# A change to a kernel

A Trainium2 kernel in raw Bass. Each change is traced through the code before it is run; then its result is given, and at the end why.

## The inputs

From the reference program:

~~~python
kernel_name = 'mk_gps_d1_gnn_r8_44b1e4'
~~~

The reference program's inputs, by name, type and shape:

~~~text
x: float32 [1250, 512]
src: int32 [40000]
dst: int32 [40000]
edge_attr_20: float32 [40000, 20]
edge_attr_3: float32 [40000, 3]
edge_weight: float32 [40000]
L0_gnn_W_in2f_s: float32 [128, 128]
L0_gnn_W_in2f_v: float32 [128, 128]
L0_gnn_Wf1: float32 [20, 128]
L0_gnn_bf1: float32 [128]
L0_gnn_Wf2: float32 [128, 768]
L0_gnn_bf2: float32 [768]
L0_gnn_W1_s: float32 [256, 128]
L0_gnn_W1_v: float32 [256, 128]
L0_gnn_W2_s: float32 [128, 128]
L0_gnn_W2_v: float32 [128, 128]
L0_mix_Wq: float32 [512, 512]
L0_mix_Wk: float32 [512, 512]
L0_mix_Wv: float32 [512, 512]
L0_mix_Wo: float32 [512, 512]
L0_mix_bo: float32 [512]
L0_ffn_Ins_tk: float32 [1, 16, 512]
L0_ffn_gate_w: float32 [512, 8]
L0_ffn_expert_w: float32 [8, 512, 512]
L0_ffn_expert_b: float32 [8, 512]
L0_ffn_gamma_w: float32 [8, 512]
L0_ffn_beta_w: float32 [8, 512, 512]
L0_ffn_rmod_w: float32 [512, 8]
~~~

## The kernel

This version passes the check below. Parts that the changes do not touch are left out, as marked.

~~~python
from contextlib import ExitStack
import numpy as np
import concourse.bass as bass
from concourse import mybir
F32 = mybir.dt.float32
F32R = mybir.dt.float32r
BF16 = mybir.dt.bfloat16
I32 = mybir.dt.int32
ALU = mybir.AluOpType
ACT = mybir.ActivationFunctionType
AX_X = mybir.AxisListType.X
ds = bass.ds
P = 128
GROUP = 512
TPQ = GROUP // P
QPI = 4
STEP = 4
RING = 4
EPS = 1e-5
def upto(i, per, j):
    return i * per + (j + 1)
def whole(i, s, n):
    return i * (QPI * n) + (s + 1) * n
def real(count):
    return not isinstance(count, int) or count >= 1
def gps_layer(nc, x, src, dst, edge_attr_20, edge_attr_3, edge_weight, W_in2f_s, W_in2f_v, Wf1, bf1, Wf2, bf2,
              W1_s, W1_v, W2_s, W2_v, Wq, Wk, Wv, Wo, bo, Ins_tk, gate_w, expert_w, expert_b, gamma_w, beta_w,
              rmod_w, out):
    N, D = x.shape
    E, R = edge_attr_20.shape
    C = W_in2f_s.shape[0]
    KD = D // P
    NB = 10
    NT = N // NB
    HEADS, DH = 8, 64
    X8, OUT = expert_w.shape[0], expert_w.shape[2]
    NI = Ins_tk.shape[1]
    GROUPS = (E + NB * (GROUP - 1)) // GROUP
    GROUPS = -(-GROUPS // QPI) * QPI
    NCOL = GROUPS * TPQ
    FULL = E // P
    REM = E - FULL * P
    RC1 = FULL + 1
    SPARE = NCOL - FULL
    REC = 4 * C + 8
    COLS = RING * STEP
    STEPS = -(-RC1 // STEP)
    LOOPED = STEPS * STEP
    MSG = 8 * C
    Y0 = float(1.0 / np.sqrt(4.0 * np.pi))
    assert NB * NT == N and NT <= P and C == P and RC1 <= LOOPED <= NCOL and REM % 32 == 0 and OUT == D
    rec_dram = nc.dram_tensor("edge_records", [NCOL * P, REC], F32, kind="Internal").ap()
    tab_dram = nc.dram_tensor("node_table", [N, 4 * C], F32, kind="Internal").ap()
    ctx = ExitStack()
    with ctx:
        def sb(name, shape, dt=F32):
            return ctx.enter_context(nc.sbuf_tensor(name, shape, dt))
        def sem(name):
            return ctx.enter_context(nc.semaphore(name))
        def sems(name, n):
            return [sem(f"{name}{k}") for k in range(n)]
        PS = ctx.enter_context(nc.psum_tensor("PS", [P, 8, 512], F32))
        X = sb("X", [P, NB, D])
# ... lines 64 to 95 left out
        ints = sb("ints", [P, 16], I32)
        goff = sb("goff", [P, GROUPS], I32)
        half = sb("half", [P, 1])
        bb = sb("bb", [P, D])
        WE_SLOTS = 3
# ... lines 101 to 103 left out
        RR = sb("RR", [P, r2_words + r1_words])
        R2, R1 = RR[:, 0:r2_words], RR[:, r2_words:r2_words + r1_words]
        at = [0]
        def r2(words):
            a = at[0]
            at[0] += words
            assert at[0] <= r2_words
            return R2[:, a:a + words]
# ... lines 112 to 133 left out
        def rounded(name, word, shape, base=r1_base):
            return nc.alloc_sbuf_tensor_at(name, shape, F32R, offset=base + 4 * word)
        fT = rounded("fT", fT_at, [P, 2, 512], r2_base)
        class Carve:
            def __init__(self, start=0):
                self.at = start
            def __call__(self, words):
                a = self.at
                self.at += words
                assert self.at <= r1_words, self.at
                return R1[:, a:a + words]
        c1 = Carve()
        wqkv = c1(3 * KD * D).rearrange("p (w k n) -> p w k n", w=3, k=KD)
        KN = c1(NB * D).rearrange("p (t n) -> p t n", t=NB)
        VN = c1(NB * D).rearrange("p (t n) -> p t n", t=NB)
        QT = c1(KD * NB * NT).rearrange("p (t k n) -> p t k n", t=NB, k=KD)
        wo = c1(KD * D).rearrange("p (k n) -> p k n", k=KD)
        c1_late = c1.at
        XN = c1(2 * D).rearrange("p (s n) -> p s n", s=2)
        XT = c1(2 * KD * NT).rearrange("p (s k n) -> p s k n", s=2, k=KD)
        TAB = c1(2 * D).rearrange("p (s n) -> p s n", s=2)
        QW = c1(D)
        wsv = c1(2 * C).rearrange("p (w n) -> p w n", w=2)
        MO = wqkv[:, 0, :, :]
# ... lines 158 to 160 left out
        ZW, ZPAD = 96, 104
# ... lines 162 to 176 left out
        ST = c2(COLS * REC).rearrange("p (s r) -> p s r", r=REC)
# ... lines 178 to 185 left out
        RBS, GBS, MBS, OHS, PSS = 6, 5, 2, 3, 4
        GROWS, MROWS = 5, 7
        c3 = [r2_words + acc_at]
        def below(words):
            c3[0] -= words
            assert c3[0] >= 0
            return RR[:, c3[0]:c3[0] + words]
        GB = below(GBS * TPQ * GROWS * C).rearrange("p (s t k n) -> p s t k n", s=GBS, t=TPQ, k=GROWS)
        RB = below(RBS * TPQ * REC).rearrange("p (s t r) -> p s t r", s=RBS, t=TPQ)
        OH = below(OHS * TPQ * P).rearrange("p (s t n) -> p s t n", s=OHS, t=TPQ)
        MB = below(MBS * TPQ * MROWS * C).rearrange("p (s t k n) -> p s t k n", s=MBS, t=TPQ, k=MROWS)
        c4 = Carve()
        AT = c4(2 * 8 * P).rearrange("p (s k n) -> p s k n", s=2, k=8)
        S1 = c4(2 * 4 * P).rearrange("p (s k n) -> p s k n", s=2, k=4)
        sz = c4(2 * P).rearrange("p (s n) -> p s n", s=2)
        XF = c4(2 * D).rearrange("p (s n) -> p s n", s=2)
# ... lines 202 to 211 left out
        c4(2 * KD * X8)
        we_high = rounded("expert_w_high", c4.at, [P, 2, KD, OUT])
        we_low = rounded("expert_w_low", c4.at + 2 * KD * OUT, [P, 2, KD, OUT])
        c4(4 * KD * OUT)
        assert c4.at <= acc_at
# ... lines 217 to 278 left out
        onehot, d_ready = sem("onehot_ready"), sem("message_d")
        summed, flushed = sem("tile_summed"), sem("group_added")
        we_in = sems("expert_w_in", WE_SLOTS)
        we_split_h, we_split_l = sem("expert_w_high_ready"), sem("expert_w_low_ready")
        gate_h, gate_l = sem("gate_high_ready"), sem("gate_low_ready")
        aT_psum, aT_ready = sem("sumsT_psum"), sem("sumsT_ready")
# ... lines 285 to 293 left out
        comb_ready, combT_psum, combT_ready, bias_psum = (sem("combine_ready"), sem("combineT_psum"),
                                                          sem("combineT_ready"), sem("expert_bias_psum"))
        eo_psum, eo_used = sem("expert_psum"), sem("expert_used")
        bias_added = sem("expert_bias_added")
        o_out = sem("output_stored")
# ... lines 299 to 301 left out
        XF_SPREAD = NB - 3
        def xf_bank(t):
            return 7 if t < XF_SPREAD else (0, 1, 7)[t - XF_SPREAD]
        MO_STEP = 1
        MI_STEP = MO_STEP + KD
        GAM_STEP = MI_STEP + 1
        Y_STEP = GAM_STEP + 1
        BETA_STEP = Y_STEP + KD * NB
        BETA_PER = 2
        BB_STEP = BETA_STEP + X8 * KD // BETA_PER
        ZERO_STEP = BB_STEP + 1
        GOFF_STEP = GAM_STEP + 3
        ZERO_PARTS = 10
        assert ZERO_STEP + ZERO_PARTS <= STEPS
        def landed(c):
            return 16 * STEP * len(range(c, STEPS, RING))
        def exists(i, c):
            return not isinstance(i, int) or RING * i + c < STEPS
        def columns_of(i, c):
            first = (i * RING + c) * STEP
            return slice(first, first + STEP) if isinstance(i, int) else ds(first, STEP)
        @block.sync
        def _(sp):
# ... lines 325 to 361 left out
            rv = rec_dram.rearrange("(g p t) r -> g p (t r)", p=P, t=TPQ)
            for q in range(GROUPS):
                if q >= RBS:
                    sp.wait_ge(onehot, (q - RBS + 1) * TPQ)
# ... lines 366 to 370 left out
            sp.wait_ge(onehot, NCOL)
            sp.wait_ge(d_ready, GROUPS)
            sp.wait_ge(pc_ready, NCOL)
            sp.wait_ge(b_ready, GROUPS)
            sp.wait_ge(summed, NCOL)
            for e in range(X8):
                if e >= WE_SLOTS:
                    sp.wait_ge(we_split_l, e - WE_SLOTS + 1)
                sp.dma_start(we[:, e % WE_SLOTS], expert_w[e].rearrange("(k p) n -> p k n", p=P))\
                    .then_inc(we_in[e % WE_SLOTS], 16)
# ... lines 381 to 388 left out
        def _(pool):
            steps = [0]
            def step(ins):
                steps[0] += 1
                ins.then_inc(pool_step, 1)
                pool.wait_ge(pool_step, steps[0])
# ... lines 395 to 421 left out
            g.iota(kd[:, :], pattern=[[P, SPARE]], base=-REM, channel_multiplier=1,
                   allow_small_or_imprecise_dtypes=True)
            g.iota(goff[:, :], pattern=[[1, GROUPS]], base=0, channel_multiplier=0).then_inc(consts, 1)
            pool.wait_ge(edge_zero, 2)
            g.dma_start(rcut[:, 0:FULL], edge_weight[0:P * FULL].rearrange("(p c) -> p c", p=P)).then_inc(rcut_in, 16)
# ... lines 427 to 448 left out
            def scatter(i, c):
                for j in range(c * STEP, (c + 1) * STEP):
                    if j % STEP == 0:
                        pool.wait_ge(w_act, upto(i, RING, c))
                    else:
                        pool.wait_ge(w_dve, upto(i, RING * (STEP - 1), c * (STEP - 1) + j % STEP - 1))
                    pool.wait_ge(staged, upto(i, RING, c))
                    pool.sem_inc(indirect_turn, 1)
                    place = bass.IndirectOffsetOnAxis(ap=idxst[:, j:j + 1], axis=0)
                    g.indirect_dma_start(out=rec_dram, out_offset=place,
                                         in_=ST[:, j, :], in_offset=None).then_inc(scattered[c], 16)
            for m in range(STEPS):
                scatter(m // RING, m % RING)
            for q in range(GROUPS):
                pool.wait_ge(rec_in[q % RBS], 16 * (q // RBS + 1))
                if q >= GBS:
# ... lines 465 to 486 left out
        def _(act):
            a = nc.scalar
            def std_of(ts, part):
                act.wait_ge(var_ready, part + 1)
                a.activation(rstd[0:NT, ts], var_eps[0:NT, ts], ACT.Sqrt).then_inc(std_ready, 1)
            def evac_xT(t):
                act.wait_ge(xT_psum, t + 1)
                if t >= 2:
                    act.wait_ge(v_psum, t - 1)
                a.activation(XT[:, t % 2, :, :].rearrange("p k n -> p (k n)"), PS[:, t % 2, 0:KD * NT], ACT.Copy)\
                    .then_inc(xT_ready, 1)
# ... lines 498 to 532 left out
            def radial(i, c):
                m = i * RING + c
                act.wait_ge(f_used, m + 1)
                if real(m - 1):
                    act.wait_ge(z_psum, m - 1)
                a.activation(fT[:, c % 2, :], PS[:, 0, :], ACT.Copy).then_inc(fT_ready, 1)
            def log_part(i, c):
                m = i * RING + c
                h = c % 2
                act.wait_ge(z_psum, m + 1)
                if real(m - 1):
                    act.wait_ge(h_ready, m - 1)
                a.activation(tz[:, h, :], PS[:, 1 + h, :], ACT.Abs).then_inc(log_stage, 1)
                act.wait_ge(log_stage, m * 3 + 1)
                a.activation(tz[:, h, :], tz[:, h, :], ACT.Exp, scale=-1.0).then_inc(log_stage, 1)
                act.wait_ge(log_stage, m * 3 + 2)
                a.activation(tz[:, h, :], tz[:, h, :], ACT.Ln, bias=half[:, 0:1], scale=0.5).then_inc(log_stage, 1)
            def high(i, c):
                m = i * RING + c
                act.wait_ge(h_ready, m + 1)
                if real((m - 1) * STEP):
                    act.wait_ge(w_psum, (m - 1) * STEP)
                a.activation(h_high[:, c % 2, :], hT[:, c % 2, :], ACT.Copy).then_inc(hh_ready, 1)
            def first_column(i, c):
                m = i * RING + c
                act.wait_ge(w_psum, m * STEP + 1)
                act.wait_ge(staged, m + 1)
                a.activation(ST[:, c * STEP, 0:4 * C], PS[:, 3, :], ACT.Copy).then_inc(w_act, 1)
            def filters(i, c):
                if exists(i, c + 1):
                    high(i, c + 1)
                first_column(i, c)
                if exists(i, c + 3):
                    log_part(i, c + 3)
                if exists(i, c + 4):
                    radial(i, c + 4)
# ... lines 569 to 578 left out
            def direction_products(q):
                act.wait_ge(g_ready, q + 1)
                for t in range(TPQ):
                    if q >= MBS:
                        act.wait_ge(summed, (q - MBS) * TPQ + t + 1)
                    for k in range(3):
                        last = a.activation(MB[:, q % MBS, t, k:k + 5:4, :], GB[:, q % GBS, t, 0:k + 3:k + 2, :],
                                            ACT.Copy, scale=RB[:, q % RBS, t, 4 * C + k:4 * C + k + 1])
                    last.then_inc(pc_ready, 1)
            for q in range(GROUPS):
                direction_products(q)
            def evac_sums(t):
                act.wait_ge(aT_psum, t + 1)
                if t >= 2:
                    act.wait_ge(sv_psum, t - 1)
                for b in range(2):
                    last = a.activation(AT[:, t % 2, 4 * b:4 * b + 4, 0:NT],
                                        PS[:, 4 * (t % 2) + b, 0:4 * NT].rearrange("p (k n) -> p k n", n=NT), ACT.Copy)
                last.then_inc(aT_ready, 1)
            def ssp_part(t):
                h = t % 2
                act.wait_ge(sv_psum, t + 1)
                if t >= 2:
                    act.wait_ge(g_psum, t - 1)
                a.activation(sz[:, h, 0:NT], PS[:, 4 * h + 2, 0:NT], ACT.Abs).then_inc(s_abs, 1)
                a.activation(S1[:, h, 1:4, 0:NT], PS[:, 4 * h + 2, NT:4 * NT].rearrange("p (k n) -> p k n", n=NT),
                             ACT.Copy).then_inc(v1_ready, 1)
                act.wait_ge(s_abs, 2 * t + 1)
                a.activation(sz[:, h, 0:NT], sz[:, h, 0:NT], ACT.Exp, scale=-1.0).then_inc(s_abs, 1)
                act.wait_ge(s_abs, 2 * t + 2)
                a.activation(sz[:, h, 0:NT], sz[:, h, 0:NT], ACT.Ln, bias=half[:, 0:1], scale=0.5).then_inc(s_ln, 1)
            def split_high(e):
                act.wait_ge(we_in[e % WE_SLOTS], 16 * (e // WE_SLOTS + 1))
                if e >= 2:
                    act.wait_ge(eo_psum, (e - 1) * NB)
                a.activation(we_high[:, e % 2, :, :], we[:, e % WE_SLOTS, :, :], ACT.Copy).then_inc(we_split_h, 1)
            def inverse_std(t):
                act.wait_ge(var2_ready, t + 1)
                a.activation(rstd[0:NT, t:t + 1], var_eps[0:NT, t:t + 1], ACT.Ln).then_inc(std2_step, 1)
                act.wait_ge(std2_step, t + 1)
                a.activation(rstd[0:NT, t:t + 1], rstd[0:NT, t:t + 1], ACT.Exp, scale=-0.5).then_inc(std2_ready, 1)
            def xT_high_part(t):
                act.wait_ge(xfT_psum, t + 1)
                a.activation(xT_high[:, :, t * NT:(t + 1) * NT],
                             PS[:, xf_bank(t), 0:KD * NT].rearrange("p (k n) -> p k n", k=KD),
                             ACT.Copy).then_inc(xT_h, 1)
# ... lines 625 to 653 left out
        def _(dve):
            v = nc.vector
            steps = [0]
            def step(ins):
                steps[0] += 1
                ins.then_inc(dve_step, 1)
                dve.wait_ge(dve_step, steps[0])
            def statistics(ts, part):
                dve.wait_ge(x_in[part], 32)
                for t in ts:
                    last = v.bn_stats(stats[0:NT, t, :], X[0:NT, t, :])
                step(last)
                for t in ts:
                    last = v.bn_aggr(aggr[0:NT, t, :], stats[0:NT, t, :])
                step(last)
                cols = slice(ts[0], ts[-1] + 1)
                v.tensor_scalar(var_eps[0:NT, cols], aggr[0:NT, cols, 1], EPS, None, ALU.add).then_inc(var_ready, 1)
                step(v.tensor_copy(mean[0:NT, cols], aggr[0:NT, cols, 0]))
            def inverse_root(ts, part):
                cols = slice(ts[0], ts[-1] + 1)
                dve.wait_ge(std_ready, part + 1)
                step(v.reciprocal(rstd[0:NT, cols], rstd[0:NT, cols]))
            def normal(t):
                if t >= 2:
                    dve.wait_ge(xT_psum, t - 1)
                v.tensor_scalar(XN[0:NT, t % 2, :], X[0:NT, t, :], mean[0:NT, t:t + 1], rstd[0:NT, t:t + 1],
                                ALU.subtract, ALU.mult).then_inc(xn_ready, 1)
# ... lines 681 to 713 left out
            def receiving_blocks():
                step(v.tensor_copy(srcf, srci))
                step(v.memset(srcf[REM:P, FULL:RC1], 1e6))
                step(v.tensor_scalar(bkt, srcf, float(NT), None, ALU.is_ge))
                for b in range(2, NB + 1):
                    step(v.scalar_tensor_tensor(bkt, srcf, float(b * NT), bkt, ALU.is_ge, ALU.add))
                v.scalar_tensor_tensor(meta[:, 0:RC1, 3], bkt, -float(NT), srcf, ALU.mult, ALU.add)
                step(v.memset(rnk, 0.0))
            def count_block(t):
                step(v.tensor_scalar(tA, bkt, float(t), None, ALU.is_equal))
                step(v.tensor_tensor_scan(tB, ones[:, 0:RC1], tA, 0.0, ALU.mult, ALU.add))
                v.tensor_copy(cnt[:, t:t + 1], tB[:, RC1 - 1:RC1]).then_inc(counts_ready, 1)
                step(v.tensor_tensor(tA, tA, tB, ALU.mult))
                step(v.tensor_tensor(rnk, rnk, tA, ALU.add))
# ... lines 728 to 742 left out
            def add_base(b):
                step(v.tensor_scalar(tA, bkt, float(b), off[:, b:b + 1], ALU.is_equal, ALU.mult))
                step(v.tensor_tensor(rnk, rnk, tA, ALU.add))
            def spare_places():
                step(v.tensor_copy(pd, kd))
                for b in range(NB):
                    step(v.tensor_scalar(tB[:, 0:SPARE], kd, cpad[:, b:b + 1], tot[:, b:b + 1], ALU.is_ge, ALU.mult))
                    step(v.tensor_tensor(pd, pd, tB[:, 0:SPARE], ALU.add))
                step(v.tensor_copy(posi[:, 0:RC1], rnk))
                step(v.tensor_copy(posi[:, RC1:NCOL], pd[:, 1:SPARE]))
                v.tensor_copy(posi[REM:P, FULL:RC1], pd[REM:P, 0:1]).then_inc(places_ready, 1)
            def shift(bank, dst, mx, psum_ready, t, signal):
                dve.wait_ge(psum_ready, t + 1)
                src3 = PS[0:NT, bank, :].rearrange("p (h d) -> p h d", h=HEADS)
                step(v.reduce_max(mx[0:NT, :], src3, AX_X))
                v.tensor_tensor(dst.rearrange("p (h d) -> p h d", h=HEADS), src3,
                                mx[0:NT, :].unsqueeze(2).to_broadcast([NT, HEADS, DH]), ALU.subtract)\
                    .then_inc(signal, 1)
            def normalise(dst, sm, exp_ready, t, signal):
                dve.wait_ge(exp_ready, t + 1)
                d3 = dst.rearrange("p (h d) -> p h d", h=HEADS)
                step(v.reduce_sum(sm[0:NT, :], d3, AX_X))
                step(v.reciprocal(sm[0:NT, :], sm[0:NT, :]))
                v.tensor_tensor(d3, d3, sm[0:NT, :].unsqueeze(2).to_broadcast([NT, HEADS, DH]), ALU.mult)\
                    .then_inc(signal, 1)
# ... lines 768 to 805 left out
            def stage_f(i, c):
                m = i * RING + c
                if real(m - 1):
                    dve.wait_ge(f_used, m - 1)
                v.tensor_copy(Fst[:, c % 2, :, 0:R].bitcast(F32R), Fe[:, columns_of(i, c), :]).then_inc(f_high, 1)
            def stage_f_low(i, c):
                m = i * RING + c
                dve.wait_ge(f_high, m + 1)
                v.tensor_tensor(Fst[:, c % 2, :, 32:32 + R], Fe[:, columns_of(i, c), :], Fst[:, c % 2, :, 0:R],
                                ALU.subtract).then_inc(f_staged, 1)
            def stage(i, c):
                cols = columns_of(i, c)
                if real(i):
                    dve.wait_ge(scattered[c], i * (16 * STEP))
                v.tensor_copy(ST[:, c * STEP:(c + 1) * STEP, 4 * C:REC], meta[:, cols, :])
                v.tensor_copy(idxst[:, c * STEP:(c + 1) * STEP], posi[:, cols]).then_inc(staged, 1)
            def hidden(i, c):
                m = i * RING + c
                h = c % 2
                dve.wait_ge(log_stage, m * 3 + 3)
                if real(m - 1):
                    dve.wait_ge(hh_ready, m - 1)
                    dve.wait_ge(hl_ready, m - 1)
                v.scalar_tensor_tensor(hT[:, h, :], PS[:, 1 + h, :], 0.0, tz[:, h, :], ALU.max, ALU.add)\
                    .then_inc(h_ready, 1)
            def low(i, c):
                m = i * RING + c
                h = c % 2
                dve.wait_ge(hh_ready, m + 1)
                if real((m - 1) * STEP):
                    dve.wait_ge(w_psum, (m - 1) * STEP)
                v.tensor_tensor(h_low[:, h, :], hT[:, h, :], h_high[:, h, :].bitcast(F32), ALU.subtract)\
                    .then_inc(hl_ready, 1)
            def column(i, c, j):
                m = i * RING + c
                dve.wait_ge(w_psum, m * STEP + j + 1)
                v.tensor_tensor(ST[:, c * STEP + j, 0:4 * C], PS[:, 3 + j, :], b2_rows, ALU.add)\
                    .then_inc(w_dve, 1)
            def context_bias(k):
                dve.wait_ge(mo_psum, k + 1)
                if k == 0:
                    dve.wait_ge(bo_in, 16)
                v.scalar_tensor_tensor(MO[:, k, :], bo_b, 1.0 / HEADS, PS[:, 7, :], ALU.mult, ALU.add).then_inc(mo_ready, 1)
            def router_parts():
                dve.wait_ge(mi_psum, 1)
                step(v.tensor_scalar(mi, PS[:, 7, 0:KD], 1.0 / NI, None, ALU.mult))
                step(v.memset(z_mi, 0.0))
                v.tensor_copy(z_mi[:, :, X8 - 1], mi)
                dve.wait_ge(tab_out[0], 32 * (NB // 2))
                v.tensor_copy(mi_bc, mi.unsqueeze(2).to_broadcast([P, KD, P])).then_inc(z_ready, 1)
                v.tensor_copy(gamT, PS[:, 7, X8:(KD + 1) * X8].rearrange("p (k e) -> p k e", k=KD))\
                    .then_inc(gamT_ready, 1)
            def router_rows():
                dve.wait_ge(gam_psum, 1)
                v.tensor_copy(gam8, PS[:, 7, 0:X8])
                v.tensor_copy(rgam, PS[:, 7, 8:8 + X8])
                v.tensor_copy(gcol[0:X8, :], PS[0:X8, 7, 16:17]).then_inc(gam_read, 1)
            def add_mix(t):
                dve.wait_ge(y_psum, t + 1)
                v.tensor_tensor(X[0:NT, t, :], X[0:NT, t, :], PS[0:NT, 7, :], ALU.add).then_inc(mix_added, 1)
            def expert_rows():
                dve.wait_ge(beta_used, X8)
                v.scalar_tensor_tensor(bb[0:X8, :], be_row, gcol[0:X8, :], PS[0:X8, 7, :], ALU.mult, ALU.add)\
                    .then_inc(router_ready, 1)
                dve.wait_ge(router_ready, 1)
            def group_offsets():
                step(v.tensor_copy(tA[:, 0:GROUPS], goff[:, :]))
                step(v.tensor_scalar(tB[:, 0:GROUPS], tA[:, 0:GROUPS], endg[:, 0:1], None, ALU.is_ge))
                for b in range(1, NB - 1):
                    step(v.scalar_tensor_tensor(tB[:, 0:GROUPS], tA[:, 0:GROUPS], endg[:, b:b + 1], tB[:, 0:GROUPS],
                                                ALU.is_ge, ALU.add))
                step(v.tensor_scalar(goff[:, :], tB[:, 0:GROUPS], float(MSG), None, ALU.mult))
            def zero_sums(n):
                words = NB * MSG // ZERO_PARTS
                v.memset(acc[:, n * words:(n + 1) * words], 0.0).then_inc(acc_zero, 1)
# ... lines 881 to 929 left out
            def scalar_parts(q):
                dve.wait_ge(rec_in[q % RBS], 16 * (q // RBS + 1))
                dve.wait_ge(gathered[q % GBS], 16 * TPQ * (q // GBS + 1))
                gb = GB[:, q % GBS]
                v.tensor_tensor(gb[:, :, 0:2, :].rearrange("p t k n -> p k t n"),
                                RB[:, q % RBS, :, 0:2 * C].rearrange("p t (k n) -> p k t n", k=2),
                                gb[:, :, 1, :].unsqueeze(1).to_broadcast([P, 2, TPQ, C]), ALU.mult).then_inc(g_ready, 1)
            def onehot_of(q, t):
                if q >= OHS and t == 0:
                    dve.wait_ge(summed, (q - OHS + 1) * TPQ)
                rec = RB[:, q % RBS, t, 4 * C:REC]
                v.tensor_scalar(OH[:, q % OHS, t, 0:NT], iota_f[:, 0:NT], rec[:, 3:4], rec[:, 5:6], ALU.is_equal,
                                ALU.mult).then_inc(onehot, 1)
            def dot_first(q):
                p = MB[:, q % MBS]
                dve.wait_ge(pc_ready, (q + 1) * TPQ)
                v.tensor_tensor(p[:, :, 4, :], p[:, :, 4, :], p[:, :, 5, :], ALU.add).then_inc(dot_sum, 1)
            def dot_second(q):
                p = MB[:, q % MBS]
                dve.wait_ge(dot_sum, 2 * q + 1)
                v.tensor_tensor(p[:, :, 4, :], p[:, :, 4, :], p[:, :, 6, :], ALU.add).then_inc(dot_sum, 1)
            def message_d(q):
                vec = GB[:, q % GBS, :, 2:5, :]
                v.tensor_tensor(vec, vec, RB[:, q % RBS, :, 2 * C:3 * C].unsqueeze(2).to_broadcast([P, TPQ, 3, C]),
                                ALU.mult).then_inc(d_ready, 1)
            def message_b(q):
                m = MB[:, q % MBS]
                dve.wait_ge(dot_sum, 2 * q + 2)
                if q >= MBS:
                    dve.wait_ge(summed, (q - MBS + 1) * TPQ)
                v.tensor_tensor(m[:, :, 3, :], m[:, :, 4, :], RB[:, q % RBS, :, 3 * C:4 * C], ALU.mult).then_inc(b_ready, 1)
            def flush(q):
                word = dve.value_load(goff[0:1, q:q + 1], min_val=0, max_val=(NB - 1) * MSG)
                dve.wait_ge(summed, (q + 1) * TPQ)
                if q:
                    dve.wait_ge(flushed, q)
                dst_ap = acc[0:NT, ds(word, MSG)]
                b = 2 * (q % PSS)
                v.tensor_tensor(dst_ap, dst_ap, PS[0:NT, b:b + 2, :].rearrange("p b n -> p (b n)"), ALU.add)\
                    .then_inc(flushed, 1)
            for c in range(RING):
                dve.wait_ge(scattered[c], landed(c))
            dve.wait_ge(acc_zero, ZERO_PARTS)
            for q in range(GROUPS + 3):
                new, old = q < GROUPS, 1 <= q <= GROUPS
                if new:
                    scalar_parts(q)
# ... lines 977 to 993 left out
            def activate(t):
                dve.wait_ge(s_ln, t + 1)
                dve.wait_ge(v1_ready, t + 1)
                v.scalar_tensor_tensor(S1[:, t % 2, 0, 0:NT], PS[:, 4 * (t % 2) + 2, 0:NT], 0.0, sz[:, t % 2, 0:NT],
                                       ALU.max, ALU.add).then_inc(s_ready, 1)
            def add_gnn(t):
                gnn = PS[0:NT, 3, :]
                dve.wait_ge(g_psum, t + 1)
                v.tensor_tensor(X[0:NT, t, 0:C], X[0:NT, t, 0:C], gnn[:, 0:C], ALU.add)
                xi = X[0:NT, t, C:D].rearrange("p (c i) -> p c i", i=3)
                v.tensor_tensor(xi, xi, gnn[:, C:D].rearrange("p (i c) -> p c i", i=3), ALU.add).then_inc(x1_ready, 1)
                dve.wait_ge(x1_ready, t + 1)
                step(v.bn_stats(stats[0:NT, t, :], X[0:NT, t, :]))
                step(v.bn_aggr(aggr[0:NT, t, :], stats[0:NT, t, :]))
                v.tensor_scalar(var_eps[0:NT, t:t + 1], aggr[0:NT, t, 1:2], EPS, None, ALU.add).then_inc(var2_ready, 1)
            def normal2_odd(t):
                dve.wait_ge(rstd2_ready, t + 1)
                if t >= 2:
                    dve.wait_ge(xfT_psum, t - 1)
                v.tensor_scalar(XF[0:NT, 1, :], X[0:NT, t, :], aggr[0:NT, t, 0:1], rstd[0:NT, t:t + 1], ALU.subtract,
                                ALU.mult).then_inc(xf_odd, 1)
            def xT_low_part(t):
                dve.wait_ge(xT_h, t + 1)
                v.tensor_tensor(xT_low[:, :, t * NT:(t + 1) * NT],
                                PS[:, xf_bank(t), 0:KD * NT].rearrange("p (k n) -> p k n", k=KD),
                                xT_high[:, :, t * NT:(t + 1) * NT].bitcast(F32), ALU.subtract).then_inc(xT_l, 1)
            def split_low(e):
                dve.wait_ge(we_split_h, e + 1)
                if e >= 2:
                    dve.wait_ge(eo_psum, (e - 1) * NB)
                v.tensor_tensor(we_low[:, e % 2, :, :], we[:, e % WE_SLOTS, :, :], we_high[:, e % 2, :, :].bitcast(F32),
                                ALU.subtract).then_inc(we_split_l, 1)
            dve.wait_ge(gate_h, 1)
            v.tensor_tensor(gate_low[:, :, :], gate[:, :, :], gate_high[:, :, :].bitcast(F32), ALU.subtract)\
# ... lines 1028 to 1064 left out
            for e in range(X8):
                for t in range(NB):
                    n = e * NB + t
                    dve.wait_ge(eo_psum, n + 1)
                    if e == 2:
                        dve.wait_ge(bias_added, t + 1)
# ... lines 1071 to 1083 left out
        def _(pe):
# ... lines 1085 to 1087 left out
            def transpose_x(t):
                pe.wait_ge(xn_ready, t + 1)
                if t >= 2:
                    pe.wait_ge(xT_ready, t - 1)
                for k in range(KD):
                    src_ap = XN[0:NT, t % 2, 0:C] if k == 0 else XN[0:NT, t % 2, C + k - 1:D:3]
                    last = te.transpose(PS[:, t % 2, k * NT:(k + 1) * NT], src_ap, idn)
                last.then_inc(xT_psum, 1)
# ... lines 1096 to 1135 left out
            def context_wo(k):
                if k == 0:
                    pe.wait_ge(wo_in, 16)
                    pe.wait_ge(ctx_ready, 2)
                else:
                    pe.wait_ge(mo_ready, k)
                te.matmul(PS[:, 7, :], ctxT[:, k, :], wo[:, k, :], start=True, stop=True).then_inc(mo_psum, 1)
            def router_inputs():
                pe.wait_ge(mo_ready, KD)
                pe.wait_ge(ffn_small_in, 64)
                for k in range(KD):
                    te.matmul(PS[:, 7, k:k + 1], ins_sb[:, k * P:(k + 1) * P], ones[0:NI, 0:1], start=True, stop=True)
                for k in range(KD):
                    last = te.transpose(PS[:, 7, (k + 1) * X8:(k + 2) * X8], gam_row[:, k * P:(k + 1) * P],
                                        ident[0:X8, 0:X8])
                last.then_inc(mi_psum, 1)
            def router_gamma():
                pe.wait_ge(z_ready, 1)
                pe.wait_ge(gamT_ready, 1)
                for lo, w in ((0, gamT), (8, rmod)):
                    for k in range(KD):
                        te.matmul(PS[:, 7, lo:lo + X8], mi_bc[:, k, :], w[:, k, :], start=(k == 0), stop=(k == KD - 1))
                for k in range(KD):
                    last = te.matmul(PS[0:X8, 7, 16:17], gamT[:, k, :], mi[:, k:k + 1], start=(k == 0),
                                     stop=(k == KD - 1))
                last.then_inc(gam_psum, 1)
            def mix(t, k):
                if k == 0:
                    pe.wait_ge(gam_read, 1)
                    pe.wait_ge(qT_ready, t + 1)
                    if t:
                        pe.wait_ge(mix_added, t)
                last = te.matmul(PS[0:NT, 7, :], QT[:, t, k, :], MO[:, k, :], start=(k == 0), stop=(k == KD - 1))
                if k == KD - 1:
                    last.then_inc(y_psum, 1)
            def beta(e, k):
                if e == 0 and k == 0:
                    pe.wait_ge(mix_added, NB)
                if k == 0:
                    pe.wait_ge(beta_in[e % 4], 16 * (e // 4 + 1))
                last = te.matmul(PS[0:ZW, 7, :], z_mi[:, k, X8 - 1 - e:X8 - 1 - e + ZW], bslot[e % 4][:, k, :],
                                 start=(e == 0 and k == 0), stop=(e == X8 - 1 and k == KD - 1))
                if k == KD - 1:
                    last.then_inc(beta_used, 1)
            def transposes(i, c):
                m = i * RING + c
                pe.wait_ge(f_staged, m + 1)
                if real(m):
                    pe.wait_ge(fT_ready, m)
                for j in range(STEP):
                    last = te.transpose(PS[:, 0, j * P:(j + 1) * P], Fst[:, c % 2, j, :], ident[:, :])
                last.then_inc(f_used, 1)
            def layer1(i, c):
                m = i * RING + c
                pe.wait_ge(fT_ready, m + 1)
                if real(m - 1):
                    pe.wait_ge(h_ready, m - 1)
                te.matmul(PS[:, 1 + c % 2, :], wf1_high[:, :], fT[:, c % 2, :], start=True, stop=False)
                te.matmul(PS[:, 1 + c % 2, :], wf1_low[:, :], fT[:, c % 2, :], start=False, stop=True)\
                    .then_inc(z_psum, 1)
            pe.wait_ge(b2_placed, 48)
            b2_parts3 = b2s[:, :, :].rearrange("p k n -> p (k n)")
            te.matmul(PS[:, 3, :], ones3[:, :], b2_parts3, start=True, stop=True).then_inc(b2_psum, 1)
            transposes(0, 0)
            transposes(0, 1)
            pe.wait_ge(wf2_l, 1)
            layer1(0, 0)
            transposes(0, 2)
            layer1(0, 1)
            transposes(0, 3)
            layer1(0, 2)
            pe.wait_ge(b2_ready, 1)
            pe.wait_ge(wf2_l, 2)
            def layer2(i, c, j):
                m = i * RING + c
                if j == 0:
                    pe.wait_ge(hl_ready, m + 1)
                if real(m) and j == 0:
                    pe.wait_ge(w_act, m)
                elif real(m):
                    pe.wait_ge(w_dve, (m - 1) * (STEP - 1) + j)
                edges = slice(j * P, (j + 1) * P)
                if j == 0:
                    te.matmul(PS[:, 3, :], ones3[:, :], b2_parts3, start=True, stop=False)
                for part, weights in ((h_high, wf2_high), (h_high, wf2_low), (h_low, wf2_high)):
                    last = te.matmul(PS[:, 3 + j, :], part[:, c % 2, edges],
                                     weights[:, :, :].rearrange("p k n -> p (k n)"),
                                     start=(j > 0 and weights is wf2_high and part is h_high), stop=part is h_low)
                last.then_inc(w_psum, 1)
            def filters(m):
                i, c = divmod(m, RING)
                layer2(i, c, 0)
                if exists(i, c + 3):
                    layer1(i, c + 3)
                layer2(i, c, 1)
                if exists(i, c + 4):
                    transposes(i, c + 4)
                layer2(i, c, 2)
                layer2(i, c, 3)
                if MO_STEP <= m < MO_STEP + KD:
                    context_wo(m - MO_STEP)
                elif m == MI_STEP:
                    router_inputs()
                elif m == GAM_STEP:
                    router_gamma()
                elif Y_STEP <= m < BETA_STEP:
                    mix((m - Y_STEP) // KD, (m - Y_STEP) % KD)
                elif BETA_STEP <= m < BB_STEP:
                    for n in range(BETA_PER):
                        beta(((m - BETA_STEP) * BETA_PER + n) // KD, ((m - BETA_STEP) * BETA_PER + n) % KD)
            for m in range(STEPS):
                filters(m)
            pe.wait_ge(h_ready, STEPS)
            pe.wait_ge(fT_ready, STEPS)
            pe.wait_ge(w_act, STEPS)
            pe.wait_ge(w_dve, STEPS * (STEP - 1))
            def sums(q):
                b = 2 * (q % PSS)
                pe.wait_ge(onehot, (q + 1) * TPQ)
                pe.wait_ge(d_ready, q + 1)
                if q >= PSS:
                    pe.wait_ge(flushed, q - PSS + 1)
                for t in range(TPQ):
                    te.matmul(PS[0:NT, b, :], OH[:, q % OHS, t, 0:NT],
                              GB[:, q % GBS, t, 1:5, :].rearrange("p k n -> p (k n)"),
                              start=(t == 0), stop=(t == TPQ - 1))
                pe.wait_ge(b_ready, q + 1)
                for t in range(TPQ):
                    te.matmul(PS[0:NT, b + 1, :], OH[:, q % OHS, t, 0:NT],
                              MB[:, q % MBS, t, 0:4, :].rearrange("p k n -> p (k n)"),
                              start=(t == 0), stop=(t == TPQ - 1)).then_inc(summed, 1)
            for q in range(GROUPS):
                sums(q)
            def transpose_sums(t):
                if t >= 2:
                    pe.wait_ge(aT_ready, t - 1)
                for k in range(8):
                    last = te.transpose(PS[:, 4 * (t % 2) + k // 4, (k % 4) * NT:(k % 4 + 1) * NT],
                                        acc[0:NT, t * MSG + k * C:t * MSG + (k + 1) * C], idn)
                last.then_inc(aT_psum, 1)
            def first_mixing(t):
                h, bank = t % 2, 4 * (t % 2) + 2
                pe.wait_ge(aT_ready, t + 1)
                if t >= 2:
                    pe.wait_ge(s_ready, t - 1)
                    pe.wait_ge(v1_ready, t - 1)
                for k in range(2):
                    te.matmul(PS[:, bank, 0:NT], w1s[:, k, :], AT[:, h, 7 * k, 0:NT], start=(k == 0), stop=(k == 1))
                for k in range(2):
                    last = te.matmul(PS[:, bank, NT:4 * NT].rearrange("p (k n) -> p k n", n=NT), w1v[:, k, :],
                                     AT[:, h, 4 - 3 * k:7 - 3 * k, 0:NT], start=(k == 0), stop=(k == 1))
                last.then_inc(sv_psum, 1)
            def second_mixing(t):
                h = t % 2
                pe.wait_ge(s_ready, t + 1)
                pe.wait_ge(v1_ready, t + 1)
                if t:
                    pe.wait_ge(x1_ready, t)
                for k in range(4):
                    last = te.matmul(PS[0:NT, 3, k * C:(k + 1) * C], S1[:, h, k, 0:NT],
                                     w2v[:, :] if k else w2s[:, :], start=True, stop=True)
                last.then_inc(g_psum, 1)
            def transpose_xf(t):
                pe.wait_ge(xf_odd if t % 2 else xf_even, t // 2 + 1)
                if t:
                    pe.wait_ge(xT_l, t if t <= XF_SPREAD else XF_SPREAD)
                if t >= XF_SPREAD:
                    pe.wait_ge(aT_ready, NB)
                for k in range(KD):
                    last = te.transpose(PS[:, xf_bank(t), k * NT:(k + 1) * NT], XF[0:NT, t % 2, k * P:(k + 1) * P], idn)
                last.then_inc(xfT_psum, 1)
            pe.wait_ge(flushed, GROUPS)
            transpose_sums(0)
            transpose_sums(1)
            first_mixing(0)
            for t in range(NB + 3):
                if t + 2 < NB:
                    transpose_sums(t + 2)
                if t + 1 < NB:
                    first_mixing(t + 1)
                if t < NB:
                    second_mixing(t)
                if t >= 3:
                    transpose_xf(t - 3)
            def split_product(psum, xs, ws):
                (xh, xl), (wh, wl) = xs, ws
                terms = [(m, w, k) for k in range(KD) for m, w in ((xh, wh), (xh, wl), (xl, wh))]
                for n, (m, w, k) in enumerate(terms):
                    last = te.matmul(psum, m[:, k, :], w[:, k, :], start=(n == 0), stop=(n == len(terms) - 1))
                return last
            pe.wait_ge(gate_l, 1)
            for q in range(len(quads)):
                t0, n = quads[q]
                pe.wait_ge(xT_l, t0 + n)
                terms = [(m, w, k) for k in range(KD)
                         for m, w in ((xT_high, gate_high), (xT_low, gate_high), (xT_high, gate_low))]
                for j, (m, w, k) in enumerate(terms):
                    last = te.matmul(PS[0:X8, 3 + q, 0:n * NT], w[:, k, :], m[:, k, t0 * NT:(t0 + n) * NT],
                                     start=(j == 0), stop=(j == len(terms) - 1))
                last.then_inc(logitT_psum, 1)
            for q, (t0, n) in enumerate(quads):
                pe.wait_ge(logitT_ready, q + 1)
                for t in range(t0, t0 + n):
                    last = te.transpose(PS[0:NT, 2, t * X8:(t + 1) * X8], comb_t[0:X8, t, :], ident[0:X8, 0:X8])
            last.then_inc(logit_psum, 1)
            for e in range(X8):
                pe.wait_ge(we_split_l, e + 1)
                for t in range(NB):
                    n = e * NB + t
                    if n == 4:
                        pe.wait_ge(comb_ready, 1)
                        for u in range(NB):
                            last = te.transpose(PS[0:X8, (0, 1, 3)[u // 4], (u % 4) * NT:(u % 4 + 1) * NT],
                                                comb[0:NT, u, :], idn)
                            if u % 4 == 3 or u == NB - 1:
                                last.then_inc(combT_psum, 1)
                    if n >= 4:
                        pe.wait_ge(eo_used, n - 3)
                    split_product(PS[0:NT, 4 + n % 4, :], [x[:, :, t * NT:(t + 1) * NT] for x in (xT_high, xT_low)],
                                  (we_high[:, e % 2], we_low[:, e % 2])).then_inc(eo_psum, 1)
                    if e == 1:
                        if t == 0:
                            pe.wait_ge(combT_ready, 3)
                        elif t >= 2:
                            pe.wait_ge(bias_added, t - 1)
                        te.matmul(PS[0:NT, t % 2, :], comb_t[0:X8, t, :], bb[0:X8, :], start=True, stop=True)\
                            .then_inc(bias_psum, 1)
_INS = ["x", "src", "dst", "edge_attr_20", "edge_attr_3", "edge_weight", "L0_gnn_W_in2f_s", "L0_gnn_W_in2f_v",
        "L0_gnn_Wf1", "L0_gnn_bf1", "L0_gnn_Wf2", "L0_gnn_bf2", "L0_gnn_W1_s", "L0_gnn_W1_v", "L0_gnn_W2_s",
        "L0_gnn_W2_v", "L0_mix_Wq", "L0_mix_Wk", "L0_mix_Wv", "L0_mix_Wo", "L0_mix_bo", "L0_ffn_Ins_tk",
        "L0_ffn_gate_w", "L0_ffn_expert_w", "L0_ffn_expert_b", "L0_ffn_gamma_w", "L0_ffn_beta_w", "L0_ffn_rmod_w"]
def kernel(**inputs):
    import concourse.bacc as bacc
    from concourse.bass_utils import run_bass_kernel_spmd
    nc = bacc.Bacc("TRN2", target_bir_lowering=False, num_devices=1)
    arrays, args = {}, []
    for name in _INS:
        a = np.ascontiguousarray(inputs[name])
        arrays[f"in_{name}"] = a
        args.append(nc.dram_tensor(f"in_{name}", a.shape, mybir.dt.from_np(a.dtype), kind="ExternalInput").ap())
    shape = tuple(np.shape(inputs["x"]))
    args.append(nc.dram_tensor("out_0", shape, F32, kind="ExternalOutput").ap())
    gps_layer(nc, *args)
    return run_bass_kernel_spmd(nc, [arrays], core_ids=[0]).results[0]["out_0"]
~~~

## The check

Each version is built for the chip and then run in the instruction-level simulator with its race detector on. The run must end, and the outputs must be finite and agree with the reference within bounds. A version can fail by a data race, a semaphore race, a deadlock, NaN or inf, wrong values, a read of memory that it has not written, or a refusal by the build. The simulator fills memory that was never written with NaN and refuses most reads of bytes that still belong to an earlier tile. The race detector takes semaphore waits and drains, with what follows from them, as order. Queue order serves between TensorE's matmuls and transposes, except in the row-tile case below; on another engine it does not order a compute instruction's write after an earlier compute instruction's read, whatever the distance. It also counts as data races, when nothing orders them, two engines on one PSUM bank and 32-partition quadrant, reads included; two matmuls from different row tiles of one tiling mode into one bank and quadrant; and two Pool instructions in which different Q7 cores both read or both write the same 16 partitions, the cores being counted from each operand's start partition. A wait on an engine's compute instruction covers its earlier compute instructions. Most reads of SBUF or PSUM bytes last written under another tensor's name are refused, padding included.

## Change 1, to the kernel above

~~~diff
--- before.py
+++ after.py
@@ -1338,8 +1338,10 @@
                 for t in range(t0, t0 + n):
                     last = te.transpose(PS[0:NT, 2, t * X8:(t + 1) * X8], comb_t[0:X8, t, :], ident[0:X8, 0:X8])
             last.then_inc(logit_psum, 1)
+            pe.wait_ge(flushed, GROUPS)
             for e in range(X8):
                 pe.wait_ge(we_split_l, e + 1)
+                reg = pe.value_load(goff[0:1, 0:1], min_val=0, max_val=1)
                 for t in range(NB):
                     n = e * NB + t
                     if n == 4:
@@ -1352,7 +1354,7 @@
                     if n >= 4:
                         pe.wait_ge(eo_used, n - 3)
                     split_product(PS[0:NT, 4 + n % 4, :], [x[:, :, t * NT:(t + 1) * NT] for x in (xT_high, xT_low)],
-                                  (we_high[:, e % 2], we_low[:, e % 2])).then_inc(eo_psum, 1)
+                                  (we_high[:, ds(reg, 1)].rearrange("p o k n -> p (o k) n"), we_low[:, ds(reg, 1)].rearrange("p o k n -> p (o k) n"))).then_inc(eo_psum, 1)
                     if e == 1:
                         if t == 0:
                             pe.wait_ge(combT_ready, 3)
~~~

### Trace

1. Hunk one adds three things on the tensor queue: `pe.wait_ge(flushed, GROUPS)` before the expert loop, and in each expert `reg = pe.value_load(goff[0:1, 0:1], min_val=0, max_val=1)`. They touch semaphore `flushed` and buffer `goff`. Hunk two changes the weight operand of `split_product` from slot `e % 2` to `ds(reg, 1)`, reshaped by `"p o k n -> p (o k) n"`. It touches `we_high` and `we_low`; banks `4 + n % 4` and `eo_psum` stay.

2. Can the new wait hang? `flush(q)` increments `flushed` once per group, and the same queue already passes `pe.wait_ge(flushed, GROUPS)` before `transpose_sums(0)`. The repeat is met at once.

3. Who writes `goff`? Pool iota fills it as I32, then `group_offsets` ends with `step(v.tensor_scalar(goff[:, :], tB[:, 0:GROUPS], float(MSG), ...))`. `step` waits for that write on the vector queue, and each flush does its own `value_load` of `goff` before its increment. The flushed wait therefore orders the new read after the write. Name and dtype are those of the passing loads, and the printed lines show no later write.

4. What value is loaded? Column 0 is the offset of group 0: the number of `endg` thresholds that 0 reaches, times `MSG` = 1024. With edges in block 0, `endg[0]` is above 0, so the value is 0. How `endg` is made is left out, but a value other than 0 would be at least 1024, outside max_val 1. So `reg` is 0 in all X8 iterations; it never depends on `e`.

5. Is the operand legal? `we_high` is [P, 2, KD, OUT], and `ds(reg, 1)` with reg in 0..1 stays within two slots. With o of size 1, joining o and k gives [P, KD, OUT]; `w[:, k, :]` is [P, OUT], 512 contiguous words as before. The start is a multiple of 4 bytes, at the same partitions. Nothing printed makes this a build refusal; eight loads into tensor-queue registers are few.

6. Trip e = 0: the queue waits `we_split_l` >= 1 and reads slot 0, holding expert 0. This is right. The ten tiles raise `eo_psum` to 10.

7. Trip e = 1: it waits `we_split_l` >= 2. `split_high(1)` and `split_low(1)` wrote slot 1, but the matmuls now read slot 0. They multiply by expert 0's weights, or by whatever slot 0 then contains. The values for odd experts are wrong.

8. Is slot 0 still protected in trip 1? `split_high(2)` writes `we_high[:, 0]` after `act.wait_ge(we_in[2], 16)` and `act.wait_ge(eo_psum, (e - 1) * NB)`, i.e. `eo_psum` >= 10. That covers expert 0's ten tiles, n = 0..9. Expert 1's tiles, n = 10..19, signal `eo_psum` 11..20. No wait in `split_high(2)` reaches 20, and no wait in trip 1 asks for `we_split_h` or `we_split_l` of 3. The scalar write and the tensor reads of the same slot 0 bytes are unordered by these printed waits.

9. The same on the vector queue: `split_low(2)` waits `we_split_h` >= 3 and `eo_psum` >= 10, then writes `we_low[:, 0]` while trip 1 reads it. The lines calling the splits are left out, so some call order might add a wait. Yet trip 2 needs `we_split_l` >= 3, and the two-slot scheme exists so that expert 2's split overlaps expert 1's tiles. The Trainium skill states that the engines run in parallel and synchronize only through semaphores, so nothing else closes it.

10. Middle trip e = 3: reads slot 0, while `split_high(4)` may write it from `eo_psum` >= 30; e = 3's tiles are 31..40. Last trip e = 7 (X8 = 8, if so): no `split_high(8)` exists, so it reads expert 6's weights, stale but stable. If a dynamic operand were taken as covering both slots, trip 0 would collide with `split_high(1)`, which has no `eo_psum` wait at all; a race under that reading too.

11. Do the other places hold? `eo_used` and `bias_added` waits are untouched. The bank rotation is unchanged, and no uninitialised slot is read, since slot 0 is written before trip 0.

12. Weighing: wrong values are certain, as odd experts use slot 0, but they appear only at the final comparison. The unordered overwrite of slot 0 by expert 2's splits during expert 1's matmuls is met earlier, in the run under the race detector. The forecast is a data race on `we_high`, with wrong values as the fallback.

Verdict before the run: it fails with a data race (chance of passing: 2 in 100).

### Result

The version failed with a data race.

~~~text
RaceCondition: Single-core race (core 0)
WRITE(expert_w_high_58) without proper synchronization with prior op READ(expert_w_high_58) which is PE instruction #2976, but this WRITE is only synchronized with PE instructions through #2960.
Prior Instruction I-17364 :  PE Matmult out=[dt.float32@PS_set+3584:[[4096, 125], [1, 512]]] in=[dt.float32r@expert_w_high_58_set:R[PE_tmp_17319][[4096, 128], [1, 512]], dt.float32r@xT_low_61_set+125:[[5000, 128], [1, 125]]] start_tensor_calc=False stop_tensor_calc=False tile_size=(128, 128) tile_position=(0, 0) 
Current Instruction I-7332 : ACT Activation wait:S[expert_psum]>=10 out=[dt.float32r@expert_w_high_58_set:[[4096, 128], [1, 2048]]] in=[dt.float32@RR_set+4096:[[44224, 128], [1, 2048]], 0, 1, 0] func=ActivationFunctionType.Copy  update:S[expert_w_high_ready]++1
~~~

## Trying a fix

Step 8 found it: the ACT write waiting for `expert_psum` >= 10 is `split_high(2)` on slot 0; PE #2976, third matmul of n = 11, lies 16 matmuls past covered #2960. A repair must restore slot parity for `we_high` and `we_low`, keeping the register.

~~~diff
--- before.py
+++ after.py
@@ -1342,5 +1342,5 @@
             for e in range(X8):
                 pe.wait_ge(we_split_l, e + 1)
-                reg = pe.value_load(goff[0:1, 0:1], min_val=0, max_val=1)
+                reg = pe.value_load(goff[0:1, 0:1], min_val=0, max_val=0)
                 for t in range(NB):
                     n = e * NB + t
@@ -1355,5 +1355,5 @@
                         pe.wait_ge(eo_used, n - 3)
                     split_product(PS[0:NT, 4 + n % 4, :], [x[:, :, t * NT:(t + 1) * NT] for x in (xT_high, xT_low)],
-                                  (we_high[:, ds(reg, 1)].rearrange("p o k n -> p (o k) n"), we_low[:, ds(reg, 1)].rearrange("p o k n -> p (o k) n"))).then_inc(eo_psum, 1)
+                                  (we_high[:, ds(reg + e % 2, 1)].rearrange("p o k n -> p (o k) n"), we_low[:, ds(reg + e % 2, 1)].rearrange("p o k n -> p (o k) n"))).then_inc(eo_psum, 1)
                     if e == 1:
                         if t == 0:
~~~

With `goff[0, 0]` equal to 0, `reg + e % 2` names slot e % 2, so expert 1 reads slot 1 while `split_high(2)` and `split_low(2)` fill slot 0; the existing `eo_psum` waits cover the reads again. Bound 0 keeps the sum within two slots. The new risks are the sum as a register expression, a bound equal to its minimum, and a detector that takes a dynamic read as both slots; the reported pair speaks against the last. Chance of passing: 86 in 100.

The patched version passed the check.

The patched version passed, so the build took the register sum and the check met no second fault; it was not run on a chip. The patch cures the fault: both weight operands follow `e % 2` again, and no order is added. It gives up the register's range: with `max_val=0` the load is declared to yield only 0, so parity alone chooses the slot. The bound was not tested apart from the sum.

## Why change 1 failed

The deciding rule is the check's: semaphore waits or drains, with what follows from them, must order one engine's write after another engine's earlier read of the same bytes, here between ScalarE and TensorE. The kernel before the change met it through `we_high[:, e % 2]` and `we_low[:, e % 2]`: an expert's tiles read the slot that the next expert's splits leave alone. The Trainium skill says engines run in parallel and synchronize only through semaphores, so the overwrite can also strike on a chip.

The trace in hindsight. The forecast of a data race was right, and step 8 decided it. Step 1 miscounts: hunk one adds two kinds of line, the `flushed` wait and the `value_load`, not three things; nothing later rests on that count. Step 4 rested on the left-out making of `endg` and on assumed edges in block 0; the reported collision fits `reg` = 0, as does the pass with `max_val=0`. Step 9 noted that the callers of the splits are left out; the result settles that no hidden wait protects the high half. The low-half race was not reported and is likely. Step 10's reading of a dynamic operand as both slots was not needed for this pair: true slot 0 suffices. The failing run stopped before the wrong weights of step 7 could be compared; the patched version passed the comparison, with `reg + e % 2` picking slots 0 and 1 in turn.

To carry over. When a ring slot index is replaced by a loaded register, compute the value for each trip and compare the slot really read with the slot that the producer's reuse wait frees.
